# A change to a kernel

A Trainium2 kernel in raw Bass for eight cores. Each change is traced through the code before it is run; then its result is given, and at the end why.

## The inputs

From the reference program:

~~~python
kernel_name = 'mk_prb_d1_jaxref_2048_d7b596'
def setup_inputs(seed: int = 0):
    np.random.seed(seed)
    _w = jnp.asarray
    def _L0_attn_setup():
        import jax, jax.numpy as jnp
        import numpy as np
        B, S, D = (2, 2048, 2048)
        N_HEADS, N_KV_HEADS = (16, 4)
        HEAD_DIM = D // N_HEADS
        def _apply_rope(xh, positions):
            Dh = xh.shape[-1]
            half = Dh // 2
            freqs = 1.0 / 10000.0 ** (jnp.arange(half, dtype=jnp.float32) / half)
            angles = positions[:, None].astype(jnp.float32) * freqs[None, :]
            cos, sin = (jnp.cos(angles), jnp.sin(angles))
            xp = xh.reshape(*xh.shape[:-1], half, 2)
            x0, x1 = (xp[..., 0], xp[..., 1])
            r0 = x0 * cos - x1 * sin
            r1 = x0 * sin + x1 * cos
            return jnp.stack([r0, r1], axis=-1).reshape(xh.shape)
        key = jax.random.key(seed)
        ks = jax.random.split(key, 5)
        x = jax.random.normal(ks[0], (B, S, D), dtype=jnp.float32)
        W_q = jax.random.normal(ks[1], (D, D), dtype=jnp.float32) * 0.02
        W_k = jax.random.normal(ks[2], (D, N_KV_HEADS * HEAD_DIM), dtype=jnp.float32) * 0.02
        W_v = jax.random.normal(ks[3], (D, N_KV_HEADS * HEAD_DIM), dtype=jnp.float32) * 0.02
        W_o = jax.random.normal(ks[4], (D, D), dtype=jnp.float32) * 0.02
        return {'x': x, 'W_q': W_q, 'W_k': W_k, 'W_v': W_v, 'W_o': W_o}
    _L0_attn_in = _L0_attn_setup()
    def _L0_ffn_setup():
        import jax, jax.numpy as jnp
        import numpy as np
        HIDDEN = 2048
        INTER = 8192
        B, S = (4, 1024)
        def _qmatmul(x, w_int8, scale):
            y = jnp.einsum('bsh,ho->bso', x, w_int8.astype(x.dtype))
            return y * scale
        key = jax.random.key(seed)
        ks = jax.random.split(key, 7)
        x = jax.random.normal(ks[0], (B, S, HIDDEN), dtype=jnp.float32)
        w_gate = jax.random.randint(ks[1], (HIDDEN, INTER), -128, 128, dtype=jnp.int32).astype(jnp.int8)
        w_up = jax.random.randint(ks[2], (HIDDEN, INTER), -128, 128, dtype=jnp.int32).astype(jnp.int8)
        w_down = jax.random.randint(ks[3], (INTER, HIDDEN), -128, 128, dtype=jnp.int32).astype(jnp.int8)
        s_gate = jax.random.uniform(ks[4], (INTER,), dtype=jnp.float32) * 0.02 + 0.001
        s_up = jax.random.uniform(ks[5], (INTER,), dtype=jnp.float32) * 0.02 + 0.001
        s_down = jax.random.uniform(ks[6], (HIDDEN,), dtype=jnp.float32) * 0.02 + 0.001
        return {'x': x, 'w_gate': w_gate, 'w_up': w_up, 'w_down': w_down, 's_gate': s_gate, 's_up': s_up, 's_down': s_down}
    _L0_ffn_in = _L0_ffn_setup()
    _d = {
        "L0_attn_x": _L0_attn_in["x"],
        "L0_attn_W_q": _L0_attn_in["W_q"],
        "L0_attn_W_k": _L0_attn_in["W_k"],
        "L0_attn_W_v": _L0_attn_in["W_v"],
        "L0_attn_W_o": _L0_attn_in["W_o"],
        "L0_ffn_w_gate": _L0_ffn_in["w_gate"],
        "L0_ffn_w_up": _L0_ffn_in["w_up"],
        "L0_ffn_w_down": _L0_ffn_in["w_down"],
        "L0_ffn_s_gate": _L0_ffn_in["s_gate"],
        "L0_ffn_s_up": _L0_ffn_in["s_up"],
        "L0_ffn_s_down": _L0_ffn_in["s_down"],
    }
    _x0 = _d["L0_attn_x"]
    _d["L0_attn_x"] = jax.random.normal(jax.random.fold_in(jax.random.key(seed), 1), (8, 2048, 2048), dtype=_x0.dtype)
    del _x0
    return _d
~~~

## The kernel

This version passes the check below.

~~~python
import contextlib
import math
import numpy as np
import concourse.bass as bass
import concourse.mybir as mybir
from concourse.bass_utils import run_bass_kernel_spmd
F32 = mybir.dt.float32
BF16 = mybir.dt.bfloat16
I8 = mybir.dt.int8
AF = mybir.ActivationFunctionType
ALU = mybir.AluOpType
AX = mybir.AxisListType
S = 2048
D = 2048
H = 16
G = 4
DC = 16
NT = 4
TS = 512
IC = 64
RING = 8
NPRE = 26
NEG_CBOUND = -1.02 / (2.0 * math.sqrt(128.0))
INV_SQRT_HD = 1.0 / math.sqrt(128.0)
class Sem:
    def __init__(self, h):
        self.h = h
        self.n = 0
def build_program():
    nc = bass.Bass("TRN2", target_bir_lowering=False)
    dt = nc.dram_tensor
    x_nat = dt("x_nat", [S, D], F32, kind="ExternalInput").ap()
    xTd = dt("xT", [D, S], F32, kind="ExternalInput").ap()
    wqd = dt("wq", [H, 128, DC, 128], F32, kind="ExternalInput").ap()
    wkd = dt("wk", [G, 128, DC, 128], F32, kind="ExternalInput").ap()
    wvd = dt("wv", [128, DC, 512], F32, kind="ExternalInput").ap()
    wod = dt("wo", [DC, 128, DC, 128], F32, kind="ExternalInput").ap()
    wgd = dt("wg8", [IC, 128, DC, 128], I8, kind="ExternalInput").ap()
    wud = dt("wu8", [IC, 128, DC, 128], I8, kind="ExternalInput").ap()
    wdd = dt("wd8", [DC, 4, 128, DC, 128], I8, kind="ExternalInput").ap()
    sgd = dt("sg", [128, IC], F32, kind="ExternalInput").ap()
    sud = dt("su", [128, IC], F32, kind="ExternalInput").ap()
    sdd = dt("sd", [128, DC], F32, kind="ExternalInput").ap()
    cosd = dt("cosT", [128, S], F32, kind="ExternalInput").ap()
    sind = dt("sinT", [128, S], F32, kind="ExternalInput").ap()
    idd = dt("ident", [128, 128], F32, kind="ExternalInput").ap()
    outd = dt("outT", [D, S], F32, kind="ExternalOutput").ap()
    xscr = dt("xn_scr", [128, DC, S], BF16).ap()
    streams = {"t": [], "v": [], "s": [], "g": [], "y": []}
    waited = {k: {} for k in streams}
    def wait(eng, *tokens):
        for tok in tokens:
            if tok is None:
                continue
            sem, val = tok
            if val > 0 and waited[eng].get(id(sem), 0) < val:
                waited[eng][id(sem)] = val
                streams[eng].append(lambda e, h=sem.h, v=val: e.wait_ge(h, v))
    stack = contextlib.ExitStack()
    with stack:
        mksem = lambda name: Sem(stack.enter_context(nc.semaphore(name)))
        done_by = {"t": mksem("s_t"), "v": mksem("s_v"), "s": mksem("s_s"), "g": mksem("s_g")}
        def op(eng, build):
            sem = done_by[eng]
            sem.n += 1
            streams[eng].append(lambda e, b=build, h=sem.h: b(e).then_inc(h, 1))
            return (sem, sem.n)
        def dma(eng, lane, build):
            lane.n += 16
            streams[eng].append(lambda e, b=build, h=lane.h: b(e).then_inc(h, 16))
            return (lane, lane.n)
        def mm(out, lhsT, rhs, start, stop):
            streams["t"].append(lambda t, o=out, l=lhsT, r=rhs, a=start, z=stop: t.matmul(
                o, l, r, start=a, stop=z, skip_group_check=True))
        def mm_last(out, lhsT, rhs, start, stop):
            return op("t", lambda t, o=out, l=lhsT, r=rhs, a=start, z=stop: t.matmul(
                o, l, r, start=a, stop=z, skip_group_check=True))
        top = [nc.sbuf_base + 31 & ~31]
        def place(name, shape, dtype, offset=None):
            size = 4 if dtype == F32 else 2
            for n in shape[1:]:
                size *= n
            if offset is None:
                offset = top[0]
                top[0] += size + 31 & ~31
            return nc.alloc_sbuf_tensor_at(name, shape, dtype, offset=offset)
        def region(size):
            at = top[0]
            top[0] += size
            return at
        KB = 1024
        ones = place("ones", [128, 128], BF16)
        ident = place("ident_sb", [128, 128], BF16)
        sg_sb = place("sg_sb", [128, IC], F32)
        su_sb = place("su_sb", [128, IC], F32)
        sgh = place("sgh", [128, IC], F32)
        sgu = place("sgu", [128, IC], F32)
        sd_sb = place("sd_sb", [128, DC], F32)
        eps_sb = place("eps_sb", [128, 1], F32)
        isq_sb = place("isq_sb", [128, 1], F32)
        kmaxs = place("kmaxs", [128, G, NT], F32)
        kmax = place("kmax", [128, G], F32)
        qmax = [place("qmax%d" % i, [128, 1], F32) for i in range(2)]
        bias_h = [place("bias_h%d" % i, [128, 1], F32) for i in range(2)]
        st6 = [place("st6_%d" % i, [128, 4, 6], F32) for i in range(2)]
        mv = [place("mv%d" % i, [128, 2, 2], F32) for i in range(2)]
        std = [place("std%d" % i, [128, 2], F32) for i in range(2)]
        rstd = [place("rstd%d" % i, [128, 2], F32) for i in range(2)]
        nmr = [place("nmr%d" % i, [128, 2], F32) for i in range(2)]
        a_kv = region(32 * KB)
        a_xn = region(16 * KB)
        a_fuse = region(64 * KB)
        a_att = region(16 * KB)
        a_exp = region(16 * KB)
        ring = [place("ring%d" % i, [128, DC, 128], BF16) for i in range(RING)]
        cos_sb = [place("cos_sb%d" % i, [128, TS], F32) for i in range(2)]
        sin_sb = [place("sin_sb%d" % i, [128, TS], F32) for i in range(2)]
        qr = [place("qr%d" % i, [128, TS], BF16) for i in range(2)]
        a_th = top[0]
        th = [place("th%d" % i, [128, TS], F32) for i in range(2)]
        rpa = place("rpa", [128, TS], F32)
        rpb = place("rpb", [128, TS], F32)
        a_acc = top[0]
        acc = place("acc", [128, 2 * TS], F32)
        hi = place("hi", [128, TS], BF16)
        lo = place("lo", [128, TS], BF16)
        rb = place("rb", [128, TS], F32)
        av_sb = place("av_sb", [128, TS], F32)
        sqb = place("sqb", [128, TS], BF16)
        assert top[0] <= nc.sbuf_usable_end, (top[0], nc.sbuf_usable_end)
        xT_sb = [place("xT_sb%d" % i, [128, TS], F32, a_th + 2 * KB * i) for i in range(2)]
        out_sb = [place("out_sb%d" % i, [128, TS], F32, a_acc + 2 * KB * i) for i in range(2)]
        kr = place("kr", [128, G, S], BF16, a_kv)
        vtm = place("vtm", [128, DC, 512], BF16, a_kv + 16 * KB)
        xn0 = place("xn0", [128, DC, TS], BF16, a_xn)
        fuse = place("fuse", [128, IC, TS], BF16, a_fuse)
        attn_t = place("attn_t", [128, H, TS], BF16, a_att)
        expT = place("expT", [128, DC, TS], BF16, a_exp)
        x_t = [place("x_t%d" % i, [128, D], F32, a_kv + 8 * KB * i) for i in range(4)]
        xn_tm = [place("xn_tm%d" % i, [128, D], BF16, a_fuse + 24 * KB + 4 * KB * i) for i in range(2)]
        wv_sb = place("wv_sb", [128, DC, 512], BF16, a_fuse + 32 * KB)
        xnp = [xn0,
               place("xn1", [128, DC, TS], BF16, a_exp),
               place("xn2", [128, DC, TS], BF16, a_att),
               place("xn3", [128, DC, TS], BF16, a_fuse + 48 * KB)]
        ps_f = [stack.enter_context(nc.psum_tensor("ps_f%d" % i, [128, 512], F32)) for i in range(3)]
        f_free = [None] * 3
        f_turn = [0]
        l_ring = [mksem("l_ring%d" % i) for i in range(RING)]
        l_x = [mksem("l_x%d" % i) for i in range(4)]
        l_const = mksem("l_const")
        l_id = mksem("l_id")
        l_wv = mksem("l_wv")
        l_cs = [mksem("l_cs%d" % i) for i in range(2)]
        l_spill = [mksem("l_spill%d" % i) for i in range(NT)]
        l_xn = mksem("l_xn")
        l_xT = [mksem("l_xT%d" % i) for i in range(2)]
        l_out = [mksem("l_out%d" % i) for i in range(2)]
        used = []
        def block(src):
            n = len(used)
            if n >= RING:
                wait("g", used[n - RING])
            loaded = dma("g", l_ring[n % RING], lambda g, i=n % RING, s=src: g.dma_start(ring[i][:], s))
            used.append(None)
            return n, ring[n % RING], loaded
        op("g", lambda g: g.memset(ones[:], 1.0))
        op("g", lambda g: g.memset(eps_sb[:], 1e-5))
        consts = op("g", lambda g: g.memset(isq_sb[:], INV_SQRT_HD))
        id_loaded = dma("g", l_id, lambda g: g.dma_start(ident[:], idd))
        wait("s", consts)
        wait("t", consts, id_loaded)
        x_free = [None] * 4
        x_loaded = [None] * 16
        def load_x(i):
            wait("y", x_free[i % 4])
            x_loaded[i] = dma("y", l_x[i % 4], lambda y, b=i % 4, r=i * 128: y.dma_start(
                x_t[b][:], x_nat[r:r + 128, :]))
        for i in range(4):
            load_x(i)
        for dst, src in ((sg_sb, sgd), (su_sb, sud), (sd_sb, sdd)):
            scales = dma("y", l_const, lambda y, d=dst, s=src: y.dma_start(d[:], s))
        cs_loaded = [None] * 2
        cs_free = [None] * 2
        def load_cs(t, b):
            wait("y", cs_free[b])
            dma("y", l_cs[b], lambda y: y.dma_start(cos_sb[b][:], cosd[:, t * TS:t * TS + TS]))
            cs_loaded[b] = dma("y", l_cs[b], lambda y: y.dma_start(sin_sb[b][:], sind[:, t * TS:t * TS + TS]))
        st6_free = [None] * 2
        nmr_free = [None] * 2
        rows_ready = [None] * 16
        rows_free = [None] * 2
        cols_ready = [[None, None] for _ in range(16)]
        t_free = [None] * 4
        t_turn = [0]
        def ln_stats(i):
            p, q = i // 2 % 2, i % 2
            wait("v", x_loaded[i], st6_free[q], nmr_free[p])
            for c in range(4):
                last = op("v", lambda v, b=i % 4, cc=c, qq=i % 2: v.bn_stats(
                    st6[qq][:, cc, :], x_t[b][:, cc * 512:cc * 512 + 512]))
            wait("v", last)
            st6_free[q] = op("v", lambda v, pp=p, qq=q: v.bn_aggr(mv[pp][:, qq, :], st6[qq][:]))
            return st6_free[q]
        def ln_scale(p, lo_, n, stats):
            wait("s", stats)
            root = op("s", lambda s: s.activation(
                std[p][:, lo_:lo_ + n], mv[p][:, lo_:lo_ + n, 1], AF.Sqrt, bias=eps_sb[:]))
            wait("v", root)
            r = op("v", lambda v: v.reciprocal(rstd[p][:, lo_:lo_ + n], std[p][:, lo_:lo_ + n]))
            wait("v", r)
            for k in range(lo_, lo_ + n):
                last = op("v", lambda v, kk=k: v.tensor_scalar(
                    nmr[p][:, kk:kk + 1], mv[p][:, kk, 0:1], rstd[p][:, kk:kk + 1], -1.0,
                    ALU.mult, ALU.mult))
            nmr_free[p] = last
            return last
        def ln_apply(i, scale_ready):
            p, q = i // 2 % 2, i % 2
            wait("s", scale_ready, x_loaded[i], rows_free[q])
            rows_ready[i] = op("s", lambda s: s.activation(
                xn_tm[q][:], x_t[i % 4][:], AF.Identity,
                bias=nmr[p][:, q:q + 1], scale=rstd[p][:, q:q + 1]))
            x_free[i % 4] = rows_ready[i]
        def ln_transpose(i):
            t, sub = i // 4, i % 4
            wait("t", rows_ready[i])
            for half in range(2):
                b = t_turn[0] % 4
                t_turn[0] += 1
                wait("t", t_free[b])
                for k in range(8):
                    done = op("t", lambda t_, bb=b, kk=k, d=half * 8 + k, q=i % 2: t_.transpose(
                        ps_t[bb][:, kk, :], xn_tm[q][:, d * 128:d * 128 + 128], ident[:]))
                eng = "v" if half == 0 else "s"
                wait(eng, done)
                dst = xnp[t][:, half * 8:half * 8 + 8, sub * 128:sub * 128 + 128]
                if half == 0:
                    t_free[b] = op("v", lambda v, d=dst, bb=b: v.tensor_copy(d, ps_t[bb][:]))
                else:
                    t_free[b] = op("s", lambda s, d=dst, bb=b: s.activation(d, ps_t[bb][:], AF.Copy))
                cols_ready[i][half] = t_free[b]
            rows_free[i % 2] = done
        th_free = [None] * 2
        gate_ready = [None] * 2
        fuse_ready = [None] * IC
        fuse_free = [None]
        def ffn_group(k, xcols):
            ic, up = k // 2, k % 2
            n, w, loaded = block((wud if up else wgd)[ic])
            b = f_turn[0] % 3
            f_turn[0] += 1
            wait("t", loaded, f_free[b])
            for tok in xcols:
                wait("t", tok)
            for d in range(DC - 1):
                mm(ps_f[b][:], w[:, d, :], xn0[:, d, :], d == 0, False)
            done = mm_last(ps_f[b][:], w[:, DC - 1, :], xn0[:, DC - 1, :], False, True)
            used[n] = done
            q = ic % 2
            if not up:
                wait("s", done, th_free[q], scale_tables)
                tanh = op("s", lambda s: s.activation(
                    th[q][:], ps_f[b][:], AF.Tanh, scale=sgh[:, ic:ic + 1]))
                wait("v", tanh)
                gate_ready[q] = op("v", lambda v: v.scalar_tensor_tensor(
                    th[q][:], th[q][:], 1.0, ps_f[b][:], ALU.add, ALU.mult))
                f_free[b] = gate_ready[q]
            else:
                wait("v", done, gate_ready[q], fuse_free[0])
                fuse_ready[ic] = op("v", lambda v: v.scalar_tensor_tensor(
                    fuse[:, ic, :], ps_f[b][:], sgu[:, ic:ic + 1], th[q][:], ALU.mult, ALU.mult))
                f_free[b] = fuse_ready[ic]
                th_free[q] = fuse_ready[ic]
            return done
        with contextlib.ExitStack() as pro:
            ps_t = [pro.enter_context(nc.psum_tensor("ps_t%d" % i, [128, 8, 128], BF16)) for i in range(4)]
            for i in range(4):
                stats = ln_stats(i)
                ln_apply(i, ln_scale(i // 2 % 2, i % 2, 1, stats))
                load_x(i + 4)
                ln_transpose(i)
            wait("v", scales)
            op("v", lambda v: v.tensor_scalar_mul(sgh[:], sg_sb[:], 0.5))
            wait("v", (done_by["v"], done_by["v"].n))
            scale_tables = op("v", lambda v: v.tensor_mul(sgu[:], sgh[:], su_sb[:]))
            wait("v", scale_tables)
            tile0 = [tok for i in range(4) for tok in cols_ready[i]]
            pair_scale = None
            for j in range(NPRE):
                i, odd = 4 + j // 2, j % 2
                ffn_group(j, tile0)
                if odd:
                    if i < 16:
                        stats = ln_stats(i)
                        if i % 2:
                            pair_scale = ln_scale(i // 2 % 2, 0, 2, stats)
                            ln_apply(i - 1, pair_scale)
                            if i + 3 < 16:
                                load_x(i + 3)
                        elif i > 4:
                            ln_apply(i - 1, pair_scale)
                            if i + 3 < 16:
                                load_x(i + 3)
                    elif i == 16:
                        ln_apply(15, pair_scale)
                    if j == 5:
                        wv_loaded = dma("g", l_wv, lambda g: g.dma_start(wv_sb[:], wvd))
                    if 6 <= i:
                        ln_transpose(i - 2)
                        if (i - 2) % 4 == 3:
                            t = (i - 2) // 4
                            for a in range(4):
                                wait("y", *cols_ready[4 * t + a])
                            spilled = dma("y", l_spill[t], lambda y, tt=t: y.dma_start(
                                xscr[:, :, tt * TS:tt * TS + TS], xnp[tt][:]))
            for i in (14, 15):
                if rows_ready[i] is None:
                    ln_apply(i, pair_scale)
                if cols_ready[i][0] is None:
                    ln_transpose(i)
            for a in range(4):
                wait("y", *cols_ready[12 + a])
            if l_spill[3].n == 0:
                dma("y", l_spill[3], lambda y: y.dma_start(xscr[:, :, 3 * TS:], xnp[3][:]))
            load_cs(0, 0)
            load_cs(1, 1)
            pro_t = [tok for tok in t_free]
        ps_s = stack.enter_context(nc.psum_tensor("ps_s", [128, 2, 512], F32))
        ps_av = stack.enter_context(nc.psum_tensor("ps_av", [128, 512], F32))
        ps_q = stack.enter_context(nc.psum_tensor("ps_q", [128, 512], F32))
        ps_m = stack.enter_context(nc.psum_tensor("ps_m", [128, 512], F32))
        m_free = [None]
        sq_free = [None]
        rp_free = [None]
        def rope(bank, dst, b):
            wait("v", cs_loaded[b], rp_free[0])
            op("v", lambda v: v.tensor_mul(rpa[:], bank[:], cos_sb[b][:]))
            op("v", lambda v: v.tensor_mul(rpb[0:64, :], bank[64:128, :], sin_sb[b][0:64, :]))
            freed = op("v", lambda v: v.tensor_mul(rpb[64:128, :], bank[0:64, :], sin_sb[b][64:128, :]))
            wait("v", freed)
            rp_free[0] = op("v", lambda v: v.tensor_add(dst, rpa[:], rpb[:]))
            return freed, rp_free[0]
        def square(bank, proj):
            wait("s", proj, sq_free[0])
            return op("s", lambda s: s.activation(sqb[:], bank[:], AF.Square))
        def norms(squared, dst):
            wait("t", squared, m_free[0])
            summed = mm_last(ps_m[:], ones[:], sqb[:], True, True)
            sq_free[0] = summed
            wait("v", summed)
            m_free[0] = op("v", lambda v: v.reduce_max(dst, ps_m[:], axis=AX.X))
            return m_free[0]
        wait("t", *pro_t)
        for i in range(16):
            wait("t", *cols_ready[i])
        wait("t", wv_loaded)
        wait("v", rows_ready[15])
        wk_blocks = []
        kv_last = [None] * NT
        banks = [ps_q, ps_av]
        k_free = [(), ()]
        v_free = [None, None]
        for t in range(NT):
            for g in range(G):
                if t == 0:
                    wk_blocks.append(block(wkd[g]))
                n, w, loaded = wk_blocks[g]
                kb, vb, tc = g % 2, g % 2, 4 * t + g
                wait("t", loaded, *k_free[kb])
                for d in range(DC - 1):
                    mm(banks[kb][:], w[:, d, :], xnp[t][:, d, :], d == 0, False)
                done = mm_last(banks[kb][:], w[:, DC - 1, :], xnp[t][:, DC - 1, :], False, True)
                if t == NT - 1:
                    used[n] = done
                squared = square(banks[kb], done)
                wait("v", done, squared)
                freed, roped = rope(banks[kb], kr[:, g, t * TS:t * TS + TS], t % 2)
                k_free[kb] = (squared, freed)
                wait("t", v_free[vb])
                for d in range(DC - 1):
                    mm(ps_s[:, vb, :], xnp[t][:, d, g * 128:g * 128 + 128], wv_sb[:, d, :], d == 0, False)
                done = mm_last(ps_s[:, vb, :], xnp[t][:, DC - 1, g * 128:g * 128 + 128],
                               wv_sb[:, DC - 1, :], False, True)
                kv_last[t] = done
                wait("s", done)
                v_free[vb] = op("s", lambda s, tt=tc, bb=vb: s.activation(
                    vtm[:, tt, :], ps_s[:, bb, :], AF.Copy))
                norms(squared, kmaxs[:, g, t:t + 1])
            cs_free[t % 2] = rp_free[0]
            if t + 2 < NT:
                load_cs(t + 2, t % 2)
        wait("v", m_free[0])
        kmax_ready = op("v", lambda v: v.reduce_max(kmax[:], kmaxs[:], axis=AX.X))
        k_ready = rp_free[0]
        v_ready = [v_free[0], v_free[1]]
        load_cs(0, 0)
        s_free = [v_free[0], v_free[1]]
        av_free = [*k_free[1]]
        q_free = [*k_free[0]]
        wait("s", (l_spill[1], l_spill[1].n), kv_last[1])
        wait("v", (l_spill[2], l_spill[2].n), kv_last[2])
        wait("v", (l_spill[3], l_spill[3].n), kv_last[3])
        qr_ready = [None, None]
        qr_free = [None, None]
        bias_ready = [None, None]
        bias_free = [None, None]
        exp_used = [[None, None] for _ in range(8)]
        out_free = [None, None]
        acc_free = [None]
        hl_free = [None]
        avs_free = [None]
        q_state = {}
        def q_proj(h, xcols):
            n, w, loaded = block(wqd[h])
            wait("t", loaded, *q_free)
            wait("t", *xcols)
            for d in range(DC - 1):
                mm(ps_q[:], w[:, d, :], xn0[:, d, :], d == 0, False)
            done = mm_last(ps_q[:], w[:, DC - 1, :], xn0[:, DC - 1, :], False, True)
            used[n] = done
            squared = square(ps_q, done)
            wait("v", done, squared, qr_free[h % 2])
            freed, qr_ready[h % 2] = rope(ps_q, qr[h % 2][:], 0)
            q_free[:] = [squared, freed]
            return squared
        def q_norm(h, squared):
            wait("v", bias_free[h % 2], bias_ready[h % 2])
            biggest = norms(squared, qmax[h % 2][:])
            wait("v", biggest, kmax_ready)
            bias_ready[h % 2] = op("v", lambda v, p=h % 2, g=h % G: v.tensor_scalar(
                bias_h[p][:], qmax[p][:], kmax[:, g:g + 1], NEG_CBOUND, ALU.add, ALU.mult))
        def scores(h, i):
            wait("t", *s_free)
            wait("t", qr_ready[h % 2], k_ready)
            mm(ps_s[:, 0, :], kr[:, h % G, 256 * i:256 * i + 128], qr[h % 2][:], True, True)
            done = mm_last(ps_s[:, 1, :], kr[:, h % G, 256 * i + 128:256 * i + 256], qr[h % 2][:], True, True)
            wait("s", done, bias_ready[h % 2], *exp_used[i])
            e = op("s", lambda s: s.activation(
                expT[:, 2 * i:2 * i + 2, :], ps_s[:], AF.Exp, bias=bias_h[h % 2][:], scale=isq_sb[:]))
            s_free[:] = [e]
            if i == 7:
                qr_free[h % 2] = done
                bias_free[h % 2] = e
            return e
        def add_up(i, e, prev):
            wait("v", e, prev)
            if i == 0:
                return None
            pair = expT[:, 2 * i:2 * i + 2, :]
            if i == 1:
                wait("v", *out_free, acc_free[0])
                last = op("v", lambda v: v.tensor_add(acc[:], expT[:, 0:2, :], pair))
                exp_used[0][1] = last
            else:
                last = op("v", lambda v: v.tensor_add(acc[:], acc[:], pair))
            exp_used[i][1] = last
            return last
        def weigh(h, i, e):
            wait("t", e, *v_ready)
            if i == 0:
                wait("t", *av_free)
            g = h % G
            mm(ps_av[:], vtm[:, 2 * i, g * 128:g * 128 + 128], expT[:, 2 * i, :], i == 0, False)
            done = mm_last(ps_av[:], vtm[:, 2 * i + 1, g * 128:g * 128 + 128], expT[:, 2 * i + 1, :],
                           False, i == 7)
            exp_used[i][0] = done
            return done
        def fold(prev):
            wait("v", prev)
            f = op("v", lambda v: v.tensor_add(acc[:, 0:TS], acc[:, 0:TS], acc[:, TS:]))
            wait("v", f, hl_free[0])
            a = op("v", lambda v: v.tensor_copy(hi[:], acc[:, 0:TS]))
            wait("v", a)
            acc_free[0] = op("v", lambda v: v.tensor_sub(lo[:], acc[:, 0:TS], hi[:]))
            return acc_free[0]
        def evacuate(av_done):
            wait("s", av_done, avs_free[0])
            e = op("s", lambda s: s.activation(av_sb[:], ps_av[:], AF.Copy))
            av_free[:] = [e]
            return e
        def total(parts):
            wait("t", parts, m_free[0])
            mm(ps_m[:], ones[:], hi[:], True, False)
            done = mm_last(ps_m[:], ones[:], lo[:], False, True)
            hl_free[0] = done
            wait("v", done, avs_free[0])
            m_free[0] = op("v", lambda v: v.reciprocal(rb[:], ps_m[:]))
            return m_free[0]
        def normalise(h, av_ready, inverse):
            wait("v", av_ready, inverse)
            avs_free[0] = op("v", lambda v: v.tensor_mul(attn_t[:, h, :], av_sb[:], rb[:]))
            return avs_free[0]
        xcols = tile0
        squared = q_proj(0, xcols)
        first = 0
        for t in range(NT):
            fill = list(range(NPRE if t == 0 else 0, 2 * IC))
            n_fill = 0
            if t == 0:
                ffn_group(fill[0], xcols)
                n_fill = 1
                q_norm(0, squared)
            ahead = None
            closing = None
            for h in range(H):
                prev = None
                for i in range(8):
                    e = scores(h, i)
                    prev = add_up(i, e, prev)
                    if closing is not None and i == 1:
                        inverse = total(closing[1])
                    due = (8 * h + i + 1) * len(fill) // (8 * H)
                    while n_fill < due:
                        ffn_last = ffn_group(fill[n_fill], xcols)
                        n_fill += 1
                    if i == 2 and h + 1 < H:
                        q_last = squared = q_proj(h + 1, xcols)
                    if i == 5 and h + 1 < H:
                        q_norm(h + 1, squared)
                    if ahead is not None:
                        hp, ip, ep = ahead
                        av_done = weigh(hp, ip, ep)
                        if ip == 7:
                            closing = (hp, parts, evacuate(av_done))
                    if closing is not None and i == 2:
                        normalise(closing[0], closing[2], inverse)
                        closing = None
                    ahead = (h, i, e)
                parts = fold(prev)
            av_done = weigh(*ahead)
            av_ready = evacuate(av_done)
            wait("y", ffn_last, q_last)
            if t + 1 < NT:
                cs_free[0] = rp_free[0]
                load_cs(t + 1, 0)
                xcols = [dma("y", l_xn, lambda y, a=(t + 1) * TS: y.dma_start(
                    xn0[:], xscr[:, :, a:a + TS]))]
            xT_free = [th_free[0], th_free[1]]
            xT_ready = [None, None]
            out_free = [None, None]
            def load_xT(dc, t0):
                wait("y", xT_free[dc % 2])
                xT_ready[dc % 2] = dma("y", l_xT[dc % 2], lambda y, r=dc * 128, b=dc % 2: y.dma_start(
                    xT_sb[b][:], xTd[r:r + 128, t0:t0 + TS]))
            load_xT(0, t * TS)
            for dc in range(DC):
                b = f_turn[0] % 3
                b2 = (f_turn[0] + 1) % 3
                f_turn[0] += 2
                for part in range(4):
                    n, w, loaded = block(wdd[dc, part])
                    wait("t", loaded, f_free[b], fuse_ready[16 * part + 15])
                    for j in range(DC - 1):
                        mm(ps_f[b][:], w[:, j, :], fuse[:, 16 * part + j, :], part == 0 and j == 0, False)
                    down = mm_last(ps_f[b][:], w[:, DC - 1, :], fuse[:, 16 * part + 15, :], False, part == 3)
                    used[n] = down
                    if dc == 0 and part == 1:
                        attn_done = normalise(H - 1, av_ready, total(parts))
                n, w, loaded = block(wod[dc])
                wait("t", loaded, f_free[b2], attn_done)
                for j in range(DC - 1):
                    mm(ps_f[b2][:], w[:, j, :], attn_t[:, j, :], j == 0, False)
                out_mm = mm_last(ps_f[b2][:], w[:, DC - 1, :], attn_t[:, DC - 1, :], False, True)
                used[n] = out_mm
                if dc + 1 < DC:
                    load_xT(dc + 1, t * TS)
                wait("v", out_mm, xT_ready[dc % 2], out_free[dc % 2], acc_free[0])
                scaled = op("v", lambda v, bb=b, p=dc % 2, c=dc: v.scalar_tensor_tensor(
                    out_sb[p][:], ps_f[bb][:], sd_sb[:, c:c + 1], xT_sb[p][:], ALU.mult, ALU.add))
                wait("v", scaled)
                summed = op("v", lambda v, bb=b2, p=dc % 2: v.tensor_add(
                    out_sb[p][:], out_sb[p][:], ps_f[bb][:]))
                f_free[b] = f_free[b2] = summed
                xT_free[dc % 2] = summed
                wait("y", summed)
                out_free[dc % 2] = dma("y", l_out[dc % 2], lambda y, p=dc % 2, r=dc * 128, a=t * TS: y.dma_start(
                    outd[r:r + 128, a:a + TS], out_sb[p][:]))
                if t + 1 < NT and dc == 12:
                    squared = q_proj(0, xcols)
                if t + 1 < NT and dc == 13:
                    q_norm(0, squared)
            th_free = [xT_free[0], xT_free[1]]
            fuse_free[0] = down
            wait("v", out_mm)
        for lane in l_out:
            wait("y", (lane, lane.n))
        with nc.Block() as block_:
            @block_.tensor
            def _(t):
                for f in streams["t"]:
                    f(t)
            @block_.vector
            def _(v):
                for f in streams["v"]:
                    f(v)
            @block_.scalar
            def _(s):
                for f in streams["s"]:
                    f(s)
            @block_.gpsimd
            def _(g):
                for f in streams["g"]:
                    f(g)
            @block_.sync
            def _(y):
                for f in streams["y"]:
                    f(y)
    return nc
def _host_layouts(W_q, W_k, W_v, W_o, wg, wu, wd, s_gate, s_up, s_down):
    perm = np.concatenate([np.arange(0, 128, 2), np.arange(1, 128, 2)])
    perm_q = np.concatenate([h * 128 + perm for h in range(H)])
    perm_k = np.concatenate([g * 128 + perm for g in range(G)])
    m = {}
    m["wq"] = np.ascontiguousarray(
        W_q[:, perm_q].reshape(DC, 128, H, 128).transpose(2, 1, 0, 3))
    m["wk"] = np.ascontiguousarray(
        W_k[:, perm_k].reshape(DC, 128, G, 128).transpose(2, 1, 0, 3))
    m["wv"] = np.ascontiguousarray(W_v.reshape(DC, 128, 512).transpose(1, 0, 2))
    m["wo"] = np.ascontiguousarray(
        W_o.reshape(DC, 128, DC, 128).transpose(2, 1, 0, 3))
    m["wg8"] = np.ascontiguousarray(
        wg.reshape(DC, 128, IC, 128).transpose(2, 1, 0, 3))
    m["wu8"] = np.ascontiguousarray(
        wu.reshape(DC, 128, IC, 128).transpose(2, 1, 0, 3))
    m["wd8"] = np.ascontiguousarray(
        wd.reshape(4, DC, 128, DC, 128).transpose(3, 0, 2, 1, 4))
    m["sg"] = np.ascontiguousarray(s_gate.reshape(IC, 128).T)
    m["su"] = np.ascontiguousarray(s_up.reshape(IC, 128).T)
    m["sd"] = np.ascontiguousarray(s_down.reshape(DC, 128).T)
    idx = np.arange(64, dtype=np.float64)
    freqs = 1.0 / 10000.0 ** (idx / 64.0)
    ang = freqs[:, None] * np.arange(S, dtype=np.float64)[None, :]
    cos, sin = np.cos(ang), np.sin(ang)
    m["cosT"] = np.concatenate([cos, cos]).astype(np.float32)
    m["sinT"] = np.concatenate([-sin, sin]).astype(np.float32)
    m["ident"] = np.eye(128, dtype=np.float32)
    return m
def kernel(L0_attn_x, L0_attn_W_q, L0_attn_W_k, L0_attn_W_v, L0_attn_W_o,
           L0_ffn_w_gate, L0_ffn_w_up, L0_ffn_w_down,
           L0_ffn_s_gate, L0_ffn_s_up, L0_ffn_s_down):
    x = np.asarray(L0_attn_x, dtype=np.float32)
    shared = _host_layouts(
        np.asarray(L0_attn_W_q, np.float32), np.asarray(L0_attn_W_k, np.float32),
        np.asarray(L0_attn_W_v, np.float32), np.asarray(L0_attn_W_o, np.float32),
        np.asarray(L0_ffn_w_gate, np.int8), np.asarray(L0_ffn_w_up, np.int8),
        np.asarray(L0_ffn_w_down, np.int8),
        np.asarray(L0_ffn_s_gate, np.float32), np.asarray(L0_ffn_s_up, np.float32),
        np.asarray(L0_ffn_s_down, np.float32))
    nc = build_program()
    in_maps = []
    for c in range(8):
        m = dict(shared)
        m["x_nat"] = np.ascontiguousarray(x[c])
        m["xT"] = np.ascontiguousarray(x[c].T)
        in_maps.append(m)
    res = run_bass_kernel_spmd(nc, in_maps, core_ids=list(range(8)))
    out = np.stack([np.asarray(res.results[c]["outT"]).T for c in range(8)], axis=0)
    return np.ascontiguousarray(out.astype(np.float32))
~~~

## The check

Each version is built for the chip and then run in the instruction-level simulator with its race detector on. The run must end, and the outputs must be finite and agree with the reference within bounds. A version can fail by a data race, a semaphore race, a deadlock, NaN or inf, wrong values, a read of memory that it has not written, or a refusal by the build. The simulator fills memory that was never written with NaN and refuses most reads of bytes that still belong to an earlier tile.

## Change 1, to the kernel above

~~~diff
--- before.py
+++ after.py
@@ -19,7 +19,7 @@
 TS = 512
 IC = 64
 RING = 8
-NPRE = 26
+NPRE = 21
 NEG_CBOUND = -1.02 / (2.0 * math.sqrt(128.0))
 INV_SQRT_HD = 1.0 / math.sqrt(128.0)
 class Sem:
@@ -222,7 +222,7 @@
                 xn_tm[q][:], x_t[i % 4][:], AF.Identity,
                 bias=nmr[p][:, q:q + 1], scale=rstd[p][:, q:q + 1]))
             x_free[i % 4] = rows_ready[i]
-        def ln_transpose(i):
+        def ln_transpose(i, halves=("v", "s")):
             t, sub = i // 4, i % 4
             wait("t", rows_ready[i])
             for half in range(2):
@@ -232,10 +232,10 @@
                 for k in range(8):
                     done = op("t", lambda t_, bb=b, kk=k, d=half * 8 + k, q=i % 2: t_.transpose(
                         ps_t[bb][:, kk, :], xn_tm[q][:, d * 128:d * 128 + 128], ident[:]))
-                eng = "v" if half == 0 else "s"
+                eng = halves[half]
                 wait(eng, done)
                 dst = xnp[t][:, half * 8:half * 8 + 8, sub * 128:sub * 128 + 128]
-                if half == 0:
+                if eng == "v":
                     t_free[b] = op("v", lambda v, d=dst, bb=b: v.tensor_copy(d, ps_t[bb][:]))
                 else:
                     t_free[b] = op("s", lambda s, d=dst, bb=b: s.activation(d, ps_t[bb][:], AF.Copy))
@@ -279,7 +279,9 @@
                 stats = ln_stats(i)
                 ln_apply(i, ln_scale(i // 2 % 2, i % 2, 1, stats))
                 load_x(i + 4)
-                ln_transpose(i)
+                if i:
+                    ln_transpose(i - 1, ("s", "s"))
+            ln_transpose(3)
             wait("v", scales)
             op("v", lambda v: v.tensor_scalar_mul(sgh[:], sg_sb[:], 0.5))
             wait("v", (done_by["v"], done_by["v"].n))
@@ -287,42 +289,30 @@
             wait("v", scale_tables)
             tile0 = [tok for i in range(4) for tok in cols_ready[i]]
             pair_scale = None
+            i, behind = 4, 4
             for j in range(NPRE):
-                i, odd = 4 + j // 2, j % 2
                 ffn_group(j, tile0)
-                if odd:
-                    if i < 16:
-                        stats = ln_stats(i)
-                        if i % 2:
-                            pair_scale = ln_scale(i // 2 % 2, 0, 2, stats)
-                            ln_apply(i - 1, pair_scale)
-                            if i + 3 < 16:
-                                load_x(i + 3)
-                        elif i > 4:
-                            ln_apply(i - 1, pair_scale)
-                            if i + 3 < 16:
-                                load_x(i + 3)
-                    elif i == 16:
-                        ln_apply(15, pair_scale)
-                    if j == 5:
-                        wv_loaded = dma("g", l_wv, lambda g: g.dma_start(wv_sb[:], wvd))
-                    if 6 <= i:
-                        ln_transpose(i - 2)
-                        if (i - 2) % 4 == 3:
-                            t = (i - 2) // 4
-                            for a in range(4):
-                                wait("y", *cols_ready[4 * t + a])
-                            spilled = dma("y", l_spill[t], lambda y, tt=t: y.dma_start(
-                                xscr[:, :, tt * TS:tt * TS + TS], xnp[tt][:]))
-            for i in (14, 15):
-                if rows_ready[i] is None:
-                    ln_apply(i, pair_scale)
-                if cols_ready[i][0] is None:
-                    ln_transpose(i)
-            for a in range(4):
-                wait("y", *cols_ready[12 + a])
-            if l_spill[3].n == 0:
-                dma("y", l_spill[3], lambda y: y.dma_start(xscr[:, :, 3 * TS:], xnp[3][:]))
+                if j == 3:
+                    wv_loaded = dma("g", l_wv, lambda g: g.dma_start(wv_sb[:], wvd))
+                if i < 16 and j % 3 != 2:
+                    stats = ln_stats(i)
+                    if i % 2:
+                        pair_scale = ln_scale(i // 2 % 2, 0, 2, stats)
+                        for k in (i - 1, i):
+                            ln_apply(k, pair_scale)
+                            if k + 4 < 16:
+                                load_x(k + 4)
+                    i += 1
+                if j >= 3 and j % 3 != 2 and behind < 16 and rows_ready[behind] is not None:
+                    ln_transpose(behind)
+                    if behind % 4 == 3:
+                        t = behind // 4
+                        for a in range(4):
+                            wait("y", *cols_ready[4 * t + a])
+                        dma("y", l_spill[t], lambda y, tt=t: y.dma_start(
+                            xscr[:, :, tt * TS:tt * TS + TS], xnp[tt][:]))
+                    behind += 1
+            assert behind == 16, behind
             load_cs(0, 0)
             load_cs(1, 1)
             pro_t = [tok for tok in t_free]
@@ -498,9 +488,13 @@
             fill = list(range(NPRE if t == 0 else 0, 2 * IC))
             n_fill = 0
             if t == 0:
-                ffn_group(fill[0], xcols)
-                n_fill = 1
+                for n_fill in (1, 2):
+                    ffn_group(fill[n_fill - 1], xcols)
                 q_norm(0, squared)
+            few = len(fill) - n_fill <= 7 * H
+            slots = [8 * h + i for h in range(H) for i in range(8) if not (few and i == 2)]
+            left = len(fill) - n_fill
+            begun = n_fill
             ahead = None
             closing = None
             for h in range(H):
@@ -510,8 +504,8 @@
                     prev = add_up(i, e, prev)
                     if closing is not None and i == 1:
                         inverse = total(closing[1])
-                    due = (8 * h + i + 1) * len(fill) // (8 * H)
-                    while n_fill < due:
+                    passed = sum(1 for k in slots if k <= 8 * h + i)
+                    while n_fill < begun + -(-left * passed // len(slots)):
                         ffn_last = ffn_group(fill[n_fill], xcols)
                         n_fill += 1
                     if i == 2 and h + 1 < H:
~~~

### Trace

1. The diff, in order.
 - `NPRE` 26 → 21: number of FFN groups in the prologue, and where `fill` begins.
 - `ln_transpose(i, halves)`: the engine draining each half of `ps_t[b]` becomes selectable.
 - First four tiles: transpose of tile i-1 comes after `ln_apply(i)`, both halves on "s"; `ln_transpose(3)` follows the loop.
 - Prologue loop: new counters `i`, `behind`. Stats run when j%3 != 2; both rows of a pair are applied at the odd tile, with `load_x(k + 4)`. Transposes run from j=3; the tail loop is replaced by an assert. Touches `x_t`, `xn_tm`, `mv/std/rstd/nmr`, `ps_t`, `xnp`, `l_spill`, `l_wv`.
 - Two fill groups at the start of t=0.
 - `few`, `slots`, `left`, `begun`: pacing of the fill groups.

2. `halves`. The default ("v","s") keeps the old route. With ("s","s"), `wait(eng, done)` goes to the scalar stream and the `else` branch issues an AF.Copy from PSUM to a bf16 SBUF tile, as half 1 already did. `t_free[b]` and `cols_ready` take that token. Legal and ordered.

3. First four tiles, slot q = i%2 of `xn_tm`. i=0: apply(0). i=1: apply(1) writes slot 1, then transpose(0), setting `rows_free[0]`. i=2: apply(2) waits `rows_free[0]` = end of transpose(0); then transpose(1). i=3: apply(3) waits end of transpose(1); then transpose(2). After the loop, transpose(3). Each overwrite follows the reader of its slot. `tile0` is built after transpose(3), so none of its tokens is None.
 Banks: 8 turns over 4 `ps_t` banks, each guarded by `t_free[b]`.

4. Counters of the prologue loop. Stats at j = 0,1,3,4,6,7,9,10,12,13,15,16 take i = 4..15. Transposes at j = 3,4,6,7,9,10,12,13,15,16,18,19 take behind = 4..15, if rows are ready. So behind ends at 16 and the assert holds. Spills come after tiles 7, 11 and 15, into `l_spill[1..3]`, all with full `cols_ready` waits.

5. Statistics buffers. Is `rstd[p]` rewritten while an apply still reads it? Pair (8,9), p=0: `wait("v", root)` precedes the reciprocal, and root sits on the scalar stream after apply(4) and apply(5). The semaphore count of root covers the applies before it, ScalarE being strict FIFO. `mv[p]` is guarded by `nmr_free[p]`, and `st6[q]` by `st6_free[q]`. Closed.

6. `x_t`. j=1: apply(4), load_x(8) into slot 0 with `wait("y", x_free[0])` = apply(4); apply(5), load_x(9) into slot 1. Tiles 6 and 7 were loaded by the first loop's i=2 and i=3. At j=4, tiles 10 and 11 are loaded behind applies 6 and 7. Ordered.

7. `xn_tm` in the prologue loop. There are two slots, and now two applies in one trip with at most one transpose per trip. Can an apply overtake the transpose of the slot's older tile?
 - j=0: stats(4). j=1: stats(5), scale, apply(4) into slot 0 waiting transpose(2), apply(5) into slot 1 waiting transpose(3). `behind` is 4 and j<3, so no transpose.
 - j=2: FFN group only.
 - j=3: stats(6); then `ln_transpose(4)`, so `rows_free[0]` = end of transpose(4), behind=5.
 - j=4: stats(7), i is odd, so `for k in (i - 1, i)`: apply(6) into slot 0 waits end of transpose(4), fine. apply(7) into slot 1 does `wait("s", scale_ready, x_loaded[i], rows_free[q])`, and `rows_free[1]` still holds the end of transpose(3). Only afterwards in this same trip is `ln_transpose(5)` emitted, and it reads `xn_tm[1]`.
 So apply(7) writes the slot that holds row block 5 with no wait on the reader of block 5.

8. Could another token order the two? TensorE side: transpose(5) waits `rows_ready[5]` (an earlier scalar count) and `t_free[2]`, `t_free[3]`, turns 10 and 11, both left by transpose(3). FFN group 4 before it waits its ring lane, `tile0` and `f_free[1]`, a vector token from group 1. None reaches apply(7).
 Scalar side: before apply(7) the latest TensorE counts waited for are the end of group 4 (tanh of group 4) and the end of transpose(4). Through the vector stream, `pair_scale` follows stats(7) and the gate op of group 4, which again imply only group 4. Transpose(5) comes later on the TensorE queue than all of these. Neither direction is ordered.

9. What timing would give: TensorE runs transpose(5) directly after group 4, while VectorE must do stats(7) and the scale chain before apply(7) starts. The values might survive on a favourable schedule, but the SBUF write and read remain unordered, which a race detector reports regardless. If apply(7) came first, tile 5's columns would hold tile 7's data.

10. The pattern recurs: j=7 emits apply(9) into slot 1 before transpose(7), with `rows_free[1]` from transpose(5). Likewise at j=10, 13 and 16. The even slot is safe each time, since its transpose is one trip earlier.

11. Removed tail. The old `for i in (14, 15)` finished rows and transposes; step 4 covers those. `wv_loaded` is set at j=3 and is waited for on "t" before K/V. `wv_sb` begins at `a_fuse` + 32 KB; fuse columns written before K/V reach only ic 9, 10 KB. `xn_tm` begins at 24 KB. No overlap.

12. NPRE odd: group 20 is the gate of ic=10, group 21 its up half, emitted first in fill. `gate_ready[0]` persists, as do `th[0]` and `ps_f`. `pro_t` holds the last token of all four `ps_t` banks, so the reuse by `ps_s` and its neighbours is covered.

13. Pacing. t=0: 107 fill groups, 2 taken, left=105, few is true, 112 slots, ceil(105·112/112) = 105, so all are emitted. t>0: left=128 over 128 slots. `n_fill` after the small loop is 2. `ffn_last` is assigned. Ring blocks still take turns in emission order with `used` set before reuse. No deadlock seen, as each wait names a token already emitted.

14. Weighing. The one fault is the write of `xn_tm[1]` by apply(7) against its read by transpose(5), from trip j=4. It depends on no data and exists on every schedule as a missing order. Wrong values are only a possible consequence. The forecast is a data race on SBUF, reported at or near the first such pair.

Verdict before the run: it fails with a data race (chance of passing: 3 in 100).

### Result

The version failed with a data race.

~~~text
RaceCondition: Single-core race (core 0)
WRITE(xn_tm1_107) without proper synchronization with prior op READ(xn_tm1_107) which is PE instruction #161, but this WRITE is only synchronized with PE instructions through #160.
Prior Instruction I-294 :  PE Matmult out=[dt.bfloat16@ps_t2_set:[[1024, 128], [1, 128]]] in=[dt.bfloat16@ident_sb_44_set:[[128, 128], [1, 128]], dt.bfloat16@xn_tm1_107_set:[[2048, 128], [1, 128]]] start_tensor_calc=True stop_tensor_calc=True is_transpose=True tile_size=(128, 128) tile_position=(0, 0)  update:S[s_t]++1
Current Instruction I-24129 : ACT Activation out=[dt.bfloat16@xn_tm1_107_set:[[2048, 128], [1, 2048]]] in=[dt.float32@x_t3_105_set:[[2048, 128], [1, 2048]], dt.float32@nmr1_67_set+1:[[2, 128], [1, 1]], dt.float32@rstd1_65_set+1:[[2, 128], [1, 1]], 0] func=ActivationFunctionType.Identity  update:S[s_s]++1
~~~

## Trying a fix

Steps 7 and 8 found it. PE #161 is the first transpose of tile 5, after group 4 ends at #160. I-24129 is apply(7): `x_t3`, `nmr1`, `xn_tm1`. A repair must record transpose(5) before apply(7); emitting the transpose first also covers trips 7, 10, 13 and 16.

~~~diff
--- before.py
+++ after.py
@@ -295,4 +295,13 @@
                 if j == 3:
                     wv_loaded = dma("g", l_wv, lambda g: g.dma_start(wv_sb[:], wvd))
+                if j >= 3 and j % 3 != 2 and behind < 16 and rows_ready[behind] is not None:
+                    ln_transpose(behind)
+                    if behind % 4 == 3:
+                        t = behind // 4
+                        for a in range(4):
+                            wait("y", *cols_ready[4 * t + a])
+                        dma("y", l_spill[t], lambda y, tt=t: y.dma_start(
+                            xscr[:, :, tt * TS:tt * TS + TS], xnp[tt][:]))
+                    behind += 1
                 if i < 16 and j % 3 != 2:
                     stats = ln_stats(i)
@@ -304,13 +313,4 @@
                                 load_x(k + 4)
                     i += 1
-                if j >= 3 and j % 3 != 2 and behind < 16 and rows_ready[behind] is not None:
-                    ln_transpose(behind)
-                    if behind % 4 == 3:
-                        t = behind // 4
-                        for a in range(4):
-                            wait("y", *cols_ready[4 * t + a])
-                        dma("y", l_spill[t], lambda y, tt=t: y.dma_start(
-                            xscr[:, :, tt * TS:tt * TS + TS], xnp[tt][:]))
-                    behind += 1
             assert behind == 16, behind
             load_cs(0, 0)
~~~

At j=4 transpose(5) now sets `rows_free[1]` before apply(7) waits for it, and every later pair follows the same order. Rows for each transpose were applied in an earlier trip, so `behind` still reaches 16. The spill waits now precede some `load_x` calls on the sync queue, but each names an already emitted token, so no cycle arises. The remaining risk is a second fault in the pacing or in buffer reuse that the first one hid. Chance of passing: 91 in 100.

The patched version passed the check.

The run confirms that, with `ln_transpose(behind)` emitted first, the detector finds no race at this pair or at the later odd tiles; the patched version was not run on a chip. The patch cures the fault. It gives up an overlap: the copies that drain `transpose(5)` now stand ahead of `stats(7)` and `apply(6)` in their queues. "A repair must record transpose(5) before apply(7)" is too strong: a separate slot for block 7 would also do.

## Why change 1 failed

The deciding rule is in the Trainium skill, "Trainium Architecture — The Big Picture": engines synchronize only through semaphores, and unsynced access to the same memory is a real hazard. So a chip is exposed too, although `transpose(5)` would likely finish first (not run). In the first kernel `ln_apply(i - 1)` waited for `transpose(i - 3)`, always emitted before it (two trips of j earlier, or in the first four tiles), so two slots sufficed.

The trace in hindsight. The forecast was right. Step 7 decided it, by noting that `rows_free[1]` still held `transpose(3)` when `apply(7)` was emitted, and step 8 closed the indirect paths. The failing run settles the pair named in step 7. The recurrences in step 10 follow from the code, but the message names none of them, and the patched version reorders them all together. The trace named no second fault, and the patched version's pass shows none. The corrupted columns of step 9 were not observed.

To carry over. When a software pipeline that reuses buffer slots is regrouped, check that each write is ordered after the reader of the slot's older block. Where a stored free-token gives that order, the reader must already have been emitted when the write takes the token. A free-token taken from a Python list covers only readers emitted before it.
